# A change to a kernel

A Trainium2 kernel in raw Bass. Each change is traced through the code before it is run; then its result is given, and at the end why.

## The inputs

From the reference program:

~~~python
kernel_name = 'mk_dlrm_tower_d1_rec_r8_9a555a'
~~~

The reference program's inputs, by name, type and shape:

~~~text
r_dense_x: float32 [512, 128]
ids: int32 [512, 26]
tbl_0: float32 [125000, 128]
tbl_1: float32 [1000, 128]
tbl_2: float32 [12500, 128]
tbl_3: float32 [12500, 128]
tbl_4: float32 [1250, 128]
tbl_5: float32 [1000, 128]
tbl_6: float32 [1250, 128]
tbl_7: float32 [12500, 128]
tbl_8: float32 [1000, 128]
tbl_9: float32 [1000, 128]
tbl_10: float32 [1000, 128]
tbl_11: float32 [1250, 128]
tbl_12: float32 [1000, 128]
tbl_13: float32 [1000, 128]
tbl_14: float32 [1000, 128]
tbl_15: float32 [12500, 128]
tbl_16: float32 [1000, 128]
tbl_17: float32 [12500, 128]
tbl_18: float32 [1250, 128]
tbl_19: float32 [1000, 128]
tbl_20: float32 [1250, 128]
tbl_21: float32 [12500, 128]
tbl_22: float32 [12500, 128]
tbl_23: float32 [1250, 128]
tbl_24: float32 [1250, 128]
tbl_25: float32 [1000, 128]
W_top1: float32 [479, 512]
b_top1: float32 [512]
W_top2: float32 [512, 256]
b_top2: float32 [256]
W_top3: float32 [256, 1]
~~~

## The kernel

This version passes the check below.

~~~python
from contextlib import ExitStack
import concourse.bass as bass
from concourse import mybir
P = 128
B = 512
D = 128
NTAB = 26
F = NTAB + 1
DENSE = NTAB
PAIRS = F * (F - 1) // 2
N1, N2 = 512, 256
TILES = B // P
S = 32
SLOTS = P // S
BANK = 512
HALF = S // 2
C1, C2 = N1 // P, N2 // P
LOOKUP = [1, 5, 8, 9, 10, 12, 13, 14, 16, 19, 25]
NL = len(LOOKUP)
FULL = 10
LATER_T = 1
VOC = 1000
VC = 8
VK = VOC // VC
VM = VK // 16 * 16
VD = 3
ACHUNKS = [2, 3, 2, 2, 3] + [2] * (NL - 5)
ABEFORE = [sum(ACHUNKS[:_k]) for _k in range(NL + 1)]
AWAY = 3
RAW = 3
WARM = 12
LOC = VC // 2
ROWB = 3
RUN = 2
GATHER = [f for f in range(NTAB) if f not in LOOKUP] + LOOKUP[FULL:]
NGA = len(GATHER)
ORDER = GATHER + LOOKUP[:FULL] + [DENSE]
SLOT_OF = {f: n for n, f in enumerate(ORDER)}
GROUPS = [[4, 4, 4, 4], [4, 4, 4, 3], [4, 4, 4, 3], [4, 4, 4, 2, 1]]
GROUP_AT = [(_t, _g, sum(GROUPS[_t][:_g]), _m) for _t in range(TILES) for _g, _m in enumerate(GROUPS[_t])]
FIRST = [sum(len(_g) for _g in GROUPS[:_t]) for _t in range(TILES + 1)]
GROUPS_AFTER = {2: [0], 3: [1], 4: [2], 5: [3], 7: [4], 8: [5], 9: [6]}
DENSE_AFTER = 6
def first_tile(k):
    return 0 if k < FULL else LATER_T
FI = F - 1
GSIZE = [3, 3, 3, 3, 3, 3, 4, 4]
GFROM = [sum(GSIZE[:_g]) for _g in range(len(GSIZE))]
GPITCH = [_a + _m for _a, _m in zip(GFROM, GSIZE)]
GAT = [sum(_m * _p for _m, _p in zip(GSIZE[:_g], GPITCH)) for _g in range(len(GSIZE) + 1)]
ZC = 3
ZK = GAT[-1] // ZC
assert ZK * ZC == GAT[-1] and ZK <= P and sum(GSIZE) == FI
AHALF = 5
JPART = [0, GFROM[2], GFROM[AHALF], FI]
def pair_rows():
    row = {(a, b): a * (2 * F - a - 1) // 2 + b - a - 1 for a in range(F) for b in range(a + 1, F)}
    out = [None] * (ZC * P)
    for g, size in enumerate(GSIZE):
        for m in range(size):
            j = GFROM[g] + m + 1
            for i in range(j):
                c, n = divmod(GAT[g] + m * GPITCH[g] + i, ZK)
                out[c * P + n] = row[tuple(sorted((ORDER[i], ORDER[j])))]
    return out
def build(nc, denseT_in, ids, ids_lookup, tables, W1, W2, b1, b2w3_in, y):
    fp32 = mybir.dt.float32
    fp32r = mybir.dt.float32r
    u32 = mybir.dt.uint32
    i32 = mybir.dt.int32
    i16 = mybir.dt.int16
    ALU = mybir.AluOpType
    ACT = mybir.ActivationFunctionType
    with ExitStack() as ctx:
        def sb(name, shape, dt=fp32):
            return ctx.enter_context(nc.sbuf_tensor(name, shape, dt))
        def ps(name, shape):
            return ctx.enter_context(nc.psum_tensor(name, shape, fp32))
        def sem(name):
            return ctx.enter_context(nc.semaphore(name))
        ids_sb = sb("ids_sb", [P, TILES, NTAB], i32)
        ids_bc = sb("ids_bc", [P, NL, B], i16)
        rows = sb("rows", [P, ROWB, NGA, D])
        ident = sb("ident", [P, P])
        ident_r = sb("ident_r", [P, P], fp32r)
        vnr_i = sb("vnr_i", [P, VC], i32)
        vnr = sb("vnr", [P, VC])
        table_raw = sb("table_raw", [VK, RAW, VC, D])
        table_hi = sb("table_hi", [VK, 2, VC, D], fp32r)
        table_lo = sb("table_lo", [VK, 2, VC, D], fp32r)
        onehot = sb("onehot", [VK, 2, VC, B], fp32r)
        away = sb("away", [VK, 2, AWAY, B])
        featT = sb("featT", [P, TILES, P // RUN, F, RUN])
        denseT = sb("denseT", [P, TILES, P])
        gramT = sb("gramT", [P, FI, S])
        z = sb("z", [P, 2, GAT[-1]])
        zT = sb("zT", [P, ZC, 2, P])
        w1 = sb("w1", [P, ZC + 1, N1])
        w2 = sb("w2", [P, C1, N2])
        b1c = sb("b1c", [P, C1])
        b2w3 = sb("b2w3", [P, 2, N2])
        h1T = sb("h1T", [P, 2, C1, P])
        h2b = sb("h2b", [P, N2])
        h2w = sb("h2w", [P, N2])
        y_sb = sb("y_sb", [P, TILES])
        ps_tp = [ps(f"ps_tp{i}", [P, 4, P]) for i in range(2)]
        ps_gram = ps("ps_gram", [P, 2, BANK])
        ps_z = ps("ps_z", [P, BANK // P, P])
        ps_h1 = [ps(f"ps_h1{i}", [P, TILES, P]) for i in range(2)]
        ps_h2_bank = ps("ps_h2", [P, BANK])
        vnr_ps = ps_z[0:VK, BANK // P - 1, 0:VC]
        last_z = [ps_tp[0][:, 0, :], ps_z[:, 1, :], ps_gram[:, 0, 0:P]]
        ps_h2 = [ps_h2_bank[:, 0:N2]] * (TILES - 1) + [ps_tp[1][:, 0:2, :].rearrange("p a b -> p (a b)")]
        table_bank = [ps_gram[:, k % 2, :] for k in range(FULL)] + [ps_h2_bank]
        ids_in = sem("ids_in")
        bc_in = [sem(f"bc_in_{k}") for k in range(NL)]
        dense_in = sem("dense_in")
        dense_used = sem("dense_used")
        w1_in = sem("w1_in")
        w1_dense_in = sem("w1_dense_in")
        w2_in = sem("w2_in")
        small_in = sem("small_in")
        raw_in = [sem(f"raw_in_{i}") for i in range(RAW)]
        ident_zero = sem("ident_zero")
        ident_ready = sem("ident_ready")
        ident_r_ready = sem("ident_r_ready")
        vnr_ready = sem("vnr_ready")
        vnr_copied = sem("vnr_copied")
        rows_in = [[sem(f"rows_in_{t}_{g}") for g in range(len(GROUPS[t]))] for t in range(TILES)]
        hi_done = sem("hi_done")
        lo_done = sem("lo_done")
        onehot_dve = sem("onehot_dve")
        away_done = sem("away_done")
        warm_done = sem("warm_done")
        onehot_act = sem("onehot_act")
        table_done = sem("table_done")
        table_used = sem("table_used")
        group_done = sem("group_done")
        group_used = sem("group_used")
        gram_done = sem("gram_done")
        gramT_done = sem("gramT_done")
        z_done = sem("z_done")
        z_act = sem("z_act")
        ztp_done = sem("ztp_done")
        zT_done = sem("zT_done")
        ztp_last = sem("ztp_last")
        zT_act = sem("zT_act")
        zT_dve = sem("zT_dve")
        h1_done = sem("h1_done")
        h1_relu = sem("h1_relu")
        h2_done = sem("h2_done")
        h2_biased = sem("h2_biased")
        y_ready = sem("y_ready")
        y_out = sem("y_out")
        def square(g):
            return gramT[:, GFROM[g]:GFROM[g] + GSIZE[g], 0:GPITCH[g]]
        def packed(t, g):
            return z[:, t % 2, GAT[g]:GAT[g + 1]].rearrange("p (j i) -> p j i", i=GPITCH[g])
        def ids_of(k):
            return ids_bc[0:VK, k, first_tile(k) * P:B]
        def h1_of(t, n):
            if t < TILES - 1:
                return ps_h1[t % 2][:, n, :]
            return ps_h1[1 - n // (C1 // 2)][:, n % (C1 // 2), :]
        def spread(k):
            return ids_lookup[:, k * B:(k + 1) * B].broadcast_to([P, B])
        block = ctx.enter_context(nc.Block())
        @block.sync
        def _(sp):
            def load_table(k):
                src = tables[LOOKUP[k]].rearrange("(k c) d -> k c d", c=VC)
                if k >= RAW:
                    sp.wait_ge(hi_done, k - RAW + 1)
                    sp.wait_ge(lo_done, 2 * (k - RAW + 1))
                sp.dma_start(table_raw[0:VM, k % RAW], src[0:VM]).then_inc(raw_in[k % RAW], 16)
                sp.dma_start(table_raw[VM:VK, k % RAW], src[VM:VK]).then_inc(raw_in[k % RAW], 16)
            def spread_ids(k):
                sp.dma_start(ids_bc[:, k, :], spread(k)).then_inc(bc_in[k], 16)
            def load_w1(c):
                sp.dma_start(w1[:, c, :], W1[:, c, :]).then_inc(w1_in, 16)
            def load_w2(c):
                sp.dma_start(w2[:, 2 * c:2 * c + 2, :], W2[:, 2 * c:2 * c + 2, :]).then_inc(w2_in, 16)
            sp.dma_start(ids_sb[:, :, :], ids.rearrange("(p t) f -> p t f", t=TILES)).then_inc(ids_in, 16)
            load_table(0)
            spread_ids(1)
            load_table(1)
            spread_ids(2)
            load_table(2)
            spread_ids(3)
            load_table(3)
            spread_ids(4)
            for k in range(RAW + 1, NL):
                load_table(k)
                if k < NL - 1:
                    spread_ids(k + 1)
                if k == RAW + 1:
                    sp.dma_start(denseT[:, :, :], denseT_in.rearrange("d (t p) -> d t p", p=P)).then_inc(dense_in, 16)
                if k == RAW + 2:
                    sp.dma_start(w1[:, ZC, :], W1[:, ZC, :]).then_inc(w1_dense_in, 16)
            for c in range(ZC):
                load_w1(c)
            sp.dma_start(b1c[:, :], b1).then_inc(small_in, 16)
            for c in range(C1 // 2):
                load_w2(c)
            sp.dma_start(b2w3[:, :, :].rearrange("p a n -> p (a n)"), b2w3_in.broadcast_to([P, 2 * N2])).then_inc(small_in, 16)
            sp.wait_ge(y_ready, TILES)
            with nc.allow_non_contiguous_dma(reason="four results of a sample row are 16 bytes"):
                sp.dma_start(y.rearrange("(p t) o -> p (t o)", t=TILES), y_sb[:, :]).then_inc(y_out, 16)
            sp.wait_ge(y_out, 16)
        @block.gpsimd
        def _(pool):
            nc.gpsimd.memset(ident[:, :], 0.0).then_inc(ident_zero, 1)
            nc.gpsimd.iota(vnr_i[:, :], pattern=[[1, VC]], base=0, channel_multiplier=VC).then_inc(vnr_ready, 1)
            pool.wait_ge(ident_zero, 1)
            nc.gpsimd.affine_select(out=ident[:, :], in_=ident[:, :], compare_op=ALU.not_equal, fill=1.0,
                                    base=0, pattern=[[-1, P]], channel_multiplier=1).then_inc(ident_ready, 1)
            pool.wait_ge(ids_in, 16)
            for t in range(TILES):
                if t >= ROWB:
                    pool.wait_ge(group_done, FIRST[t - ROWB + 1])
                for g, count in enumerate(GROUPS[t]):
                    at = sum(GROUPS[t][:g])
                    for n in range(at, at + count):
                        f = GATHER[n]
                        nc.gpsimd.indirect_dma_start(
                            out=rows[:, t % ROWB, n, :], out_offset=None, in_=tables[f],
                            in_offset=bass.IndirectOffsetOnAxis(ap=ids_sb[:, t, f:f + 1].bitcast(u32), axis=0),
                        ).then_inc(rows_in[t][g], 16)
        @block.tensor
        def _(pe):
            def keep_busy(count):
                for _ in range(count):
                    nc.tensor.matmul(ps_h1[0][:, 0:ZC, :], ident_r[:, :],
                                     ident_r[:, :].rearrange("k (o p) -> k o p", o=1).broadcast_to([P, ZC, P]),
                                     start=True, stop=True)
            def lookup(k):
                if 2 <= k < FULL:
                    pe.wait_ge(table_used, k - 1)
                at = first_tile(k) * P
                pe.wait_ge(hi_done, k + 1)
                for n in range(2 * VC):
                    part, c = (n // VC, n % VC) if k == 0 else (n % 2, n // 2)
                    if c in (0, VD) and part == 0:
                        pe.wait_ge(onehot_dve, 2 * k + c // VD + 1)
                    if c == VC - ACHUNKS[k] and part == 0:
                        pe.wait_ge(onehot_act, k + 1)
                    if c in (0, LOC) and part == 1:
                        pe.wait_ge(lo_done, 2 * k + c // LOC + 1)
                    last = nc.tensor.matmul(table_bank[k][:, at:B], (table_hi, table_lo)[part][:, k % 2, c, :],
                                            onehot[:, k % 2, c, at:B], start=n == 0, stop=n == 2 * VC - 1)
                last.then_inc(table_done, 1)
            def transpose_group(n):
                t, g, at, m = GROUP_AT[n]
                if n >= 2:
                    pe.wait_ge(group_used, n - 1)
                pe.wait_ge(rows_in[t][g], 16 * m)
                for k in range(m):
                    last = nc.tensor.transpose(ps_tp[n % 2][:, k, :], rows[:, t % ROWB, at + k, :], ident[:, :])
                last.then_inc(group_done, 1)
            def gram(t, bank):
                if bank == 0:
                    pe.wait_ge(group_used, FIRST[t + 1])
                    pe.wait_ge(table_used, FULL if t < LATER_T else NL)
                    pe.wait_ge(dense_used, 1 if t == 0 else 2)
                    if t >= 1:
                        pe.wait_ge(gramT_done, t)
                for k in range(HALF):
                    for s in range(SLOTS):
                        p = s * S + bank * HALF + k
                        last = nc.tensor.matmul(ps_gram[s * S:s * S + FI, bank, k * FI:(k + 1) * FI], featT[:, t, p // RUN, 0:FI, p % RUN],
                                                featT[:, t, p // RUN, 1:F, p % RUN], start=True, stop=True, tile_position=(0, s * S))
                last.then_inc(gram_done, 1)
            def transpose_z(t):
                pe.wait_ge(z_done, t + 1)
                if t >= 1:
                    pe.wait_ge(zT_done, t)
                for c in range(ZC):
                    last = nc.tensor.transpose(ps_z[0:ZK, c, :], z[:, t % 2, c * ZK:(c + 1) * ZK], ident[:, :])
                last.then_inc(ztp_done, 1)
            def transpose_last_z(c):
                t = TILES - 1
                if c == 0:
                    pe.wait_ge(z_act, AHALF)
                else:
                    pe.wait_ge(z_done, t + c)
                if c == 1:
                    pe.wait_ge(zT_done, t)
                nc.tensor.transpose(last_z[c][0:ZK], z[:, t % 2, c * ZK:(c + 1) * ZK], ident[:, :]).then_inc(ztp_last, 1)
            def layer1_dense(t, columns=range(C1)):
                if t == 0:
                    pe.wait_ge(dense_in, 16)
                    pe.wait_ge(w1_dense_in, 16)
                elif 2 <= t < TILES - 1 or columns[-1] < C1 // 2:
                    pe.wait_ge(h1_relu, C1 * (t - 1))
                elif t == TILES - 1:
                    pe.wait_ge(h1_relu, C1 * t)
                for n in columns:
                    nc.tensor.matmul(h1_of(t, n), w1[:, ZC, n * P:(n + 1) * P], denseT[:, t, :],
                                     start=n == 0 or t == TILES - 1 and n == C1 // 2, stop=False)
            def layer1_pairs(t, c, columns=range(C1)):
                for n in columns:
                    last = nc.tensor.matmul(h1_of(t, n), w1[0:ZK, c, n * P:(n + 1) * P], zT[0:ZK, c, t % 2, :],
                                            start=False, stop=c == ZC - 1 and n == columns[-1])
                if c == ZC - 1:
                    last.then_inc(h1_done, 1)
            def pairs(t):
                if t == 0:
                    pe.wait_ge(w1_in, 16 * ZC)
                pe.wait_ge(zT_done, t + 1)
                for c in range(ZC):
                    layer1_pairs(t, c)
            def layer2(t):
                if t == 0:
                    pe.wait_ge(w2_in, 16 * C1 // 2)
                elif t < TILES - 1:
                    pe.wait_ge(y_ready, t)
                for c in range(C1):
                    pe.wait_ge(h1_relu, C1 * t + c + 1)
                    last = nc.tensor.matmul(ps_h2[t], h1T[:, t % 2, c, :], w2[:, c, :],
                                            start=c == 0 and t < TILES - 1, stop=c == C1 - 1)
                last.then_inc(h2_done, 1)
            def bias_last():
                pe.wait_ge(group_used, FIRST[TILES])
                nc.tensor.matmul(ps_h2[TILES - 1], ident[:, :], b2w3[:, 0, :], start=True, stop=False)
            pe.wait_ge(ident_r_ready, 1)
            keep_busy(WARM)
            pe.wait_ge(ident_ready, 1)
            for k in range(FULL):
                lookup(k)
                for n in GROUPS_AFTER.get(k, []):
                    transpose_group(n)
                if k == DENSE_AFTER:
                    layer1_dense(0)
            gram(0, 0)
            lookup(FULL)
            gram(0, 1)
            transpose_group(FIRST[2] - 1)
            layer1_dense(1)
            transpose_group(FIRST[2])
            transpose_z(0)
            transpose_group(FIRST[2] + 1)
            pairs(0)
            gram(1, 0)
            layer2(0)
            gram(1, 1)
            layer1_dense(2)
            transpose_group(FIRST[2] + 2)
            transpose_z(1)
            transpose_group(FIRST[2] + 3)
            pairs(1)
            gram(2, 0)
            layer2(1)
            gram(2, 1)
            layer1_dense(TILES - 1, range(C1 // 2))
            transpose_group(FIRST[3])
            transpose_group(FIRST[3] + 1)
            transpose_z(2)
            pe.wait_ge(zT_done, TILES - 1)
            for c in range(ZC):
                layer1_pairs(2, c)
                transpose_group(FIRST[3] + 2 + c)
            t = TILES - 1
            gram(t, 0)
            layer2(t - 1)
            gram(t, 1)
            layer1_dense(t, range(C1 // 2, C1))
            bias_last()
            for c in range(ZC):
                transpose_last_z(c)
                if c == 1:
                    pe.wait_ge(zT_act, 1)
                    layer1_pairs(t, 0)
            for c in range(1, ZC):
                pe.wait_ge(zT_dve, c)
                for half in range(2):
                    layer1_pairs(t, c, range(half * C1 // 2, (half + 1) * C1 // 2))
            layer2(t)
        @block.scalar
        def _(act):
            def split_hi(k):
                act.wait_ge(raw_in[k % RAW], 32 * (k // RAW + 1))
                if k >= 2:
                    act.wait_ge(table_done, k - 1)
                nc.scalar.copy(table_hi[:, k % 2], table_raw[:, k % RAW]).then_inc(hi_done, 1)
            def write_away(k):
                act.wait_ge(bc_in[k], 16)
                if k >= 2:
                    act.wait_ge(onehot_act, k - 1)
                at = first_tile(k) * P
                for a in range(ACHUNKS[k]):
                    c = VC - ACHUNKS[k] + a
                    nc.scalar.activation(away[:, k % 2, a, at:B], ids_of(k), ACT.Abs,
                                         scale=-1.0, bias=vnr[0:VK, c:c + 1]).then_inc(away_done, 1)
            def write_onehot(k):
                if k >= 2:
                    act.wait_ge(table_done, k - 1)
                at = first_tile(k) * P
                act.wait_ge(away_done, ABEFORE[k + 1])
                nc.scalar.activation(onehot[:, k % 2, VC - ACHUNKS[k]:VC, at:B], away[:, k % 2, 0:ACHUNKS[k], at:B], ACT.Relu,
                                     scale=-1.0, bias=1.0).then_inc(onehot_act, 1)
            def copy_table(k):
                t = first_tile(k)
                act.wait_ge(table_done, k + 1)
                nc.scalar.copy(featT[:, t:TILES, :, SLOT_OF[LOOKUP[k]], :].rearrange("d t p r -> d (t p) r"),
                               table_bank[k][:, t * P:B].rearrange("d (p r) -> d p r", r=RUN)).then_inc(table_used, 1)
            def copy_dense(tiles):
                act.wait_ge(dense_in, 16)
                nc.scalar.copy(featT[:, tiles, :, SLOT_OF[DENSE], :].rearrange("d t p r -> d (t p) r"),
                               denseT[:, tiles, :].rearrange("d t (p r) -> d (t p) r", r=RUN)).then_inc(dense_used, 1)
            def copy_group(n):
                t, g, at, m = GROUP_AT[n]
                act.wait_ge(group_done, n + 1)
                nc.scalar.copy(featT[:, t, :, at:at + m, :].rearrange("d p f r -> d f p r"),
                               ps_tp[n % 2][:, 0:m, :].rearrange("d f (p r) -> d f p r", r=RUN)).then_inc(group_used, 1)
            def relu1(t):
                if t == 0:
                    act.wait_ge(small_in, 32)
                for n in range(C1):
                    if n == 0:
                        act.wait_ge(h1_done, t + 1)
                    elif n == C1 // 2 and t == TILES - 1:
                        act.wait_ge(h1_done, t + 2)
                    nc.scalar.activation(h1T[:, t % 2, n, :], h1_of(t, n), ACT.Relu,
                                         bias=b1c[:, n:n + 1]).then_inc(h1_relu, 1)
            act.dma_start(ids_bc[:, 0, :], spread(0)).then_inc(bc_in[0], 16)
            act.wait_ge(vnr_copied, 1)
            nc.scalar.activation(away[:, 0, 0, 0:VC], vnr[0:VK, :], ACT.Abs).then_inc(warm_done, 1)
            act.wait_ge(warm_done, 1)
            write_away(0)
            write_onehot(0)
            split_hi(0)
            write_away(1)
            split_hi(1)
            for k in range(1, FULL):
                write_onehot(k)
                if k == FULL - 1:
                    copy_dense(slice(0, 1))
                write_away(k + 1)
                split_hi(k + 1)
                copy_table(k - 1)
                for n in GROUPS_AFTER.get(k - 1, []):
                    copy_group(n)
            write_onehot(FULL)
            copy_table(FULL - 1)
            for n in GROUPS_AFTER[FULL - 1]:
                copy_group(n)
            copy_table(FULL)
            copy_dense(slice(1, TILES))
            for n in range(FIRST[2] - 1, FIRST[2] + 2):
                copy_group(n)
            relu1(0)
            copy_group(FIRST[2] + 2)
            copy_group(FIRST[2] + 3)
            relu1(1)
            for n in range(FIRST[3], FIRST[4]):
                copy_group(n)
            relu1(2)
            t = TILES - 1
            act.wait_ge(ztp_done, t - 1)
            for g in range(AHALF):
                act.wait_ge(gramT_done, t + (1 if g < 2 else 2))
                nc.scalar.copy(packed(t, g), square(g)).then_inc(z_act, 1)
            act.wait_ge(ztp_last, 1)
            act.wait_ge(h1_done, t - 1)
            nc.scalar.copy(zT[0:ZK, 0, t % 2, :], last_z[0][0:ZK]).then_inc(zT_act, 1)
            relu1(t)
        @block.vector
        def _(dve):
            def split_lo(k, c):
                dve.wait_ge(hi_done, k + 1)
                if k >= 2:
                    dve.wait_ge(table_done, k - 1)
                nc.vector.tensor_tensor(table_lo[:, k % 2, c:c + LOC], table_raw[:, k % RAW, c:c + LOC],
                                        table_hi[:, k % 2, c:c + LOC].bitcast(fp32), ALU.subtract).then_inc(lo_done, 1)
            def write_onehot(k, c):
                dve.wait_ge(bc_in[k], 16)
                if k >= 2:
                    dve.wait_ge(table_done, k - 1)
                at = first_tile(k) * P
                end = VD if c == 0 else VC - ACHUNKS[k]
                part = [VK, end - c, B - at]
                nc.vector.tensor_tensor(
                    onehot[:, k % 2, c:end, at:B],
                    ids_of(k).rearrange("k (o b) -> k o b", o=1).broadcast_to(part),
                    vnr_ps[:, c:end].rearrange("k (c o) -> k c o", o=1).broadcast_to(part),
                    ALU.is_equal).then_inc(onehot_dve, 1)
            def table(k):
                write_onehot(k, 0)
                split_lo(k, 0)
                write_onehot(k, VD)
                split_lo(k, LOC)
            def transpose_gram(t, low=0, high=FI):
                dve.wait_ge(gram_done, 2 * (t + 1))
                if t >= 1:
                    dve.wait_ge(z_done, t)
                nc.vector.transpose(gramT[:, low:high, :],
                                    ps_gram[:, :, 0:HALF * FI].rearrange("p b (q j) -> p j b q", j=FI)[:, low:high]
                                    ).then_inc(gramT_done, 1)
            def pack_pairs(t, groups=range(len(GSIZE))):
                dve.wait_ge(gramT_done, t + (3 if t == TILES - 1 else 1))
                if t >= 2:
                    dve.wait_ge(ztp_done, t - 1)
                for g in groups:
                    last = nc.vector.tensor_copy(packed(t, g), square(g))
                last.then_inc(z_done, 1)
            def copy_zT(t):
                dve.wait_ge(ztp_done, t + 1)
                if t >= 2:
                    dve.wait_ge(h1_done, t - 1)
                nc.vector.tensor_copy(zT[0:ZK, :, t % 2, :], ps_z[0:ZK, 0:ZC, :]).then_inc(zT_done, 1)
            def copy_last_zT(c):
                t = TILES - 1
                dve.wait_ge(ztp_last, c + 1)
                dve.wait_ge(h1_done, t - 1)
                nc.vector.tensor_copy(zT[0:ZK, c, t % 2, :], last_z[c][0:ZK]).then_inc(zT_dve, 1)
            def finish(t):
                dve.wait_ge(h2_done, t + 1)
                if t == 0:
                    dve.wait_ge(small_in, 32)
                src = ps_h2[t]
                if t < TILES - 1:
                    if t >= 1:
                        dve.wait_ge(y_ready, t)
                    nc.vector.tensor_tensor(h2b[:, :], ps_h2[t], b2w3[:, 0, :], ALU.add).then_inc(h2_biased, 1)
                    dve.wait_ge(h2_biased, t + 1)
                    src = h2b[:, :]
                nc.vector.scalar_tensor_tensor(h2w[:, :], src, 0.0, b2w3[:, 1, :], op0=ALU.max, op1=ALU.mult,
                                               accum_out=y_sb[:, t:t + 1]).then_inc(y_ready, 1)
            dve.wait_ge(vnr_ready, 1)
            nc.vector.tensor_copy(vnr[:, :], vnr_i[:, :]).then_inc(vnr_copied, 1)
            nc.vector.tensor_copy(vnr_ps, vnr_i[0:VK, :]).then_inc(vnr_copied, 1)
            dve.wait_ge(ident_ready, 1)
            nc.vector.tensor_copy(ident_r[:, :], ident[:, :]).then_inc(ident_r_ready, 1)
            dve.wait_ge(vnr_copied, 2)
            write_onehot(0, 0)
            write_onehot(0, VD)
            split_lo(0, 0)
            split_lo(0, LOC)
            for k in range(1, NL):
                table(k)
            transpose_gram(0)
            pack_pairs(0)
            copy_zT(0)
            finish(0)
            transpose_gram(1)
            pack_pairs(1)
            copy_zT(1)
            finish(1)
            transpose_gram(2)
            pack_pairs(2)
            copy_zT(2)
            finish(2)
            for low, high in zip(JPART, JPART[1:]):
                transpose_gram(TILES - 1, low, high)
            pack_pairs(TILES - 1, range(AHALF, AHALF + 2))
            pack_pairs(TILES - 1, range(AHALF + 2, len(GSIZE)))
            copy_last_zT(1)
            copy_last_zT(2)
            finish(TILES - 1)
_INS = ["denseT", "ids", "ids_lookup"] + [f"tbl_{i}" for i in range(NTAB)] + ["W1", "W2", "b1", "b2w3"]
def kernel(**inputs):
    import numpy as _np
    import concourse.bacc as _bacc
    from concourse import mybir as _mybir
    from concourse.bass_utils import run_bass_kernel_spmd as _run
    a = {name: _np.ascontiguousarray(value) for name, value in inputs.items()}
    a["denseT"] = a["r_dense_x"].reshape(P, TILES, D).transpose(2, 1, 0).reshape(D, B)
    by_feature = a["ids"].reshape(P, TILES, NTAB).transpose(2, 1, 0)[_np.array(LOOKUP)]
    a["ids_lookup"] = _np.ascontiguousarray(by_feature).view(_np.int16).reshape(1, NL * B, 2)[:, :, 0]
    rows = pair_rows()
    w1 = _np.zeros(((ZC + 1) * P, N1), _np.float32)
    kept = _np.array([n for n, r in enumerate(rows) if r is not None])
    w1[kept] = a["W_top1"][_np.array([r for r in rows if r is not None])]
    w1[ZC * P:] = a["W_top1"][PAIRS:]
    a["W1"] = w1.reshape(ZC + 1, P, N1).transpose(1, 0, 2)
    a["W2"] = a["W_top2"].reshape(C1, P, N2).transpose(1, 0, 2)
    a["b1"] = a["b_top1"].reshape(C1, P).T
    a["b2w3"] = _np.concatenate([a["b_top2"], a["W_top3"][:, 0]]).reshape(1, 2 * N2)
    nc = _bacc.Bacc("TRN2", target_bir_lowering=False, num_devices=1)
    arrays, aps = {}, []
    for name in _INS:
        x = _np.ascontiguousarray(a[name])
        arrays[f"in_{name}"] = x
        aps.append(nc.dram_tensor(f"in_{name}", x.shape, _mybir.dt.from_np(x.dtype), kind="ExternalInput").ap())
    y = nc.dram_tensor("out_y", (B, 1), _mybir.dt.float32, kind="ExternalOutput").ap()
    build(nc, aps[0], aps[1], aps[2], aps[3:3 + NTAB], *aps[3 + NTAB:], y)
    r = _run(nc, [arrays], core_ids=[0])
    return r.results[0]["out_y"]
~~~

## The check

Each version is built for the chip and then run in the instruction-level simulator with its race detector on. The run must end, and the outputs must be finite and agree with the reference within bounds. A version can fail by a data race, a semaphore race, a deadlock, NaN or inf, wrong values, a read of memory that it has not written, or a refusal by the build. The simulator fills memory that was never written with NaN and refuses most reads of bytes that still belong to an earlier tile.

## Change 1, to the kernel above

~~~diff
--- before.py
+++ after.py
@@ -28,7 +28,8 @@
 ABEFORE = [sum(ACHUNKS[:_k]) for _k in range(NL + 1)]
 AWAY = 3
 RAW = 3
-WARM = 12
+WARM = [5, 12]
+IDP = 32
 LOC = VC // 2
 ROWB = 3
 RUN = 2
@@ -78,8 +79,11 @@
             return ctx.enter_context(nc.psum_tensor(name, shape, fp32))
         def sem(name):
             return ctx.enter_context(nc.semaphore(name))
-        ids_sb = sb("ids_sb", [P, TILES, NTAB], i32)
-        ids_bc = sb("ids_bc", [P, NL, B], i16)
+        ids_sb = sb("ids_sb", [P, TILES, IDP], i32)
+        ids_row = sb("ids_row", [1, B], i16)
+        ids_row_f = sb("ids_row_f", [1, B], mybir.dt.float16)
+        ones_f = sb("ones_f", [1, P], mybir.dt.float16)
+        ids_bc = sb("ids_bc", [P, NL - 1, B], i16)
         rows = sb("rows", [P, ROWB, NGA, D])
         ident = sb("ident", [P, P])
         ident_r = sb("ident_r", [P, P], fp32r)
@@ -109,11 +113,18 @@
         ps_h1 = [ps(f"ps_h1{i}", [P, TILES, P]) for i in range(2)]
         ps_h2_bank = ps("ps_h2", [P, BANK])
         vnr_ps = ps_z[0:VK, BANK // P - 1, 0:VC]
+        ids_ps = ps_h2_bank[0:VK, :]
         last_z = [ps_tp[0][:, 0, :], ps_z[:, 1, :], ps_gram[:, 0, 0:P]]
         ps_h2 = [ps_h2_bank[:, 0:N2]] * (TILES - 1) + [ps_tp[1][:, 0:2, :].rearrange("p a b -> p (a b)")]
         table_bank = [ps_gram[:, k % 2, :] for k in range(FULL)] + [ps_h2_bank]
         ids_in = sem("ids_in")
-        bc_in = [sem(f"bc_in_{k}") for k in range(NL)]
+        row_in = sem("row_in")
+        row_cast = sem("row_cast")
+        ones_ready = sem("ones_ready")
+        ids_spread = sem("ids_spread")
+        raw_first = sem("raw_first")
+        hi_first = sem("hi_first")
+        bc_in = [sem(f"bc_in_{k}") for k in range(1, NL)]
         dense_in = sem("dense_in")
         dense_used = sem("dense_used")
         w1_in = sem("w1_in")
@@ -157,7 +168,9 @@
         def packed(t, g):
             return z[:, t % 2, GAT[g]:GAT[g + 1]].rearrange("p (j i) -> p j i", i=GPITCH[g])
         def ids_of(k):
-            return ids_bc[0:VK, k, first_tile(k) * P:B]
+            if k == 0:
+                return ids_ps
+            return ids_bc[0:VK, k - 1, first_tile(k) * P:B]
         def h1_of(t, n):
             if t < TILES - 1:
                 return ps_h1[t % 2][:, n, :]
@@ -169,18 +182,27 @@
         def _(sp):
             def load_table(k):
                 src = tables[LOOKUP[k]].rearrange("(k c) d -> k c d", c=VC)
+                if k == 0:
+                    h = slice(0, LOC)
+                    sp.dma_start(table_raw[0:VM, 0, h], src[0:VM, h]).then_inc(raw_first, 16)
+                    sp.dma_start(table_raw[VM:VK, 0, h], src[VM:VK, h]).then_inc(raw_first, 16)
+                    h = slice(LOC, VC)
+                    sp.dma_start(table_raw[0:VM, 0, h], src[0:VM, h]).then_inc(raw_in[0], 16)
+                    sp.dma_start(table_raw[VM:VK, 0, h], src[VM:VK, h]).then_inc(raw_in[0], 16)
+                    return
                 if k >= RAW:
                     sp.wait_ge(hi_done, k - RAW + 1)
                     sp.wait_ge(lo_done, 2 * (k - RAW + 1))
                 sp.dma_start(table_raw[0:VM, k % RAW], src[0:VM]).then_inc(raw_in[k % RAW], 16)
                 sp.dma_start(table_raw[VM:VK, k % RAW], src[VM:VK]).then_inc(raw_in[k % RAW], 16)
             def spread_ids(k):
-                sp.dma_start(ids_bc[:, k, :], spread(k)).then_inc(bc_in[k], 16)
+                sp.dma_start(ids_bc[:, k - 1, :], spread(k)).then_inc(bc_in[k - 1], 16)
             def load_w1(c):
                 sp.dma_start(w1[:, c, :], W1[:, c, :]).then_inc(w1_in, 16)
             def load_w2(c):
                 sp.dma_start(w2[:, 2 * c:2 * c + 2, :], W2[:, 2 * c:2 * c + 2, :]).then_inc(w2_in, 16)
-            sp.dma_start(ids_sb[:, :, :], ids.rearrange("(p t) f -> p t f", t=TILES)).then_inc(ids_in, 16)
+            sp.dma_start(ids_sb[:, :, :], ids).then_inc(ids_in, 16)
+            sp.wait_ge(ids_in, 16)
             load_table(0)
             spread_ids(1)
             load_table(1)
@@ -210,6 +232,7 @@
         @block.gpsimd
         def _(pool):
             nc.gpsimd.memset(ident[:, :], 0.0).then_inc(ident_zero, 1)
+            nc.gpsimd.memset(ones_f[:, :], 1.0).then_inc(ones_ready, 1)
             nc.gpsimd.iota(vnr_i[:, :], pattern=[[1, VC]], base=0, channel_multiplier=VC).then_inc(vnr_ready, 1)
             pool.wait_ge(ident_zero, 1)
             nc.gpsimd.affine_select(out=ident[:, :], in_=ident[:, :], compare_op=ALU.not_equal, fill=1.0,
@@ -237,9 +260,11 @@
                 if 2 <= k < FULL:
                     pe.wait_ge(table_used, k - 1)
                 at = first_tile(k) * P
-                pe.wait_ge(hi_done, k + 1)
+                pe.wait_ge(*((hi_first, 1) if k == 0 else (hi_done, k + 1)))
                 for n in range(2 * VC):
                     part, c = (n // VC, n % VC) if k == 0 else (n % 2, n // 2)
+                    if k == 0 and n == LOC:
+                        pe.wait_ge(hi_done, 1)
                     if c in (0, VD) and part == 0:
                         pe.wait_ge(onehot_dve, 2 * k + c // VD + 1)
                     if c == VC - ACHUNKS[k] and part == 0:
@@ -323,7 +348,11 @@
                 pe.wait_ge(group_used, FIRST[TILES])
                 nc.tensor.matmul(ps_h2[TILES - 1], ident[:, :], b2w3[:, 0, :], start=True, stop=False)
             pe.wait_ge(ident_r_ready, 1)
-            keep_busy(WARM)
+            keep_busy(WARM[0])
+            pe.wait_ge(ones_ready, 1)
+            pe.wait_ge(row_cast, 1)
+            nc.tensor.matmul(ids_ps, ones_f[:, 0:VK], ids_row_f[:, :], start=True, stop=True).then_inc(ids_spread, 1)
+            keep_busy(WARM[1])
             pe.wait_ge(ident_ready, 1)
             for k in range(FULL):
                 lookup(k)
@@ -378,12 +407,21 @@
         @block.scalar
         def _(act):
             def split_hi(k):
+                if k == 0:
+                    act.wait_ge(raw_first, 32)
+                    nc.scalar.copy(table_hi[:, 0, 0:LOC], table_raw[:, 0, 0:LOC]).then_inc(hi_first, 1)
+                    act.wait_ge(raw_in[0], 32)
+                    nc.scalar.copy(table_hi[:, 0, LOC:VC], table_raw[:, 0, LOC:VC]).then_inc(hi_done, 1)
+                    return
                 act.wait_ge(raw_in[k % RAW], 32 * (k // RAW + 1))
                 if k >= 2:
                     act.wait_ge(table_done, k - 1)
                 nc.scalar.copy(table_hi[:, k % 2], table_raw[:, k % RAW]).then_inc(hi_done, 1)
             def write_away(k):
-                act.wait_ge(bc_in[k], 16)
+                if k == 0:
+                    act.wait_ge(ids_spread, 1)
+                else:
+                    act.wait_ge(bc_in[k - 1], 16)
                 if k >= 2:
                     act.wait_ge(onehot_act, k - 1)
                 at = first_tile(k) * P
@@ -422,7 +460,7 @@
                         act.wait_ge(h1_done, t + 2)
                     nc.scalar.activation(h1T[:, t % 2, n, :], h1_of(t, n), ACT.Relu,
                                          bias=b1c[:, n:n + 1]).then_inc(h1_relu, 1)
-            act.dma_start(ids_bc[:, 0, :], spread(0)).then_inc(bc_in[0], 16)
+            act.dma_start(ids_row[:, :], ids_lookup[:, 0:B]).then_inc(row_in, 16)
             act.wait_ge(vnr_copied, 1)
             nc.scalar.activation(away[:, 0, 0, 0:VC], vnr[0:VK, :], ACT.Abs).then_inc(warm_done, 1)
             act.wait_ge(warm_done, 1)
@@ -467,13 +505,16 @@
         @block.vector
         def _(dve):
             def split_lo(k, c):
-                dve.wait_ge(hi_done, k + 1)
+                dve.wait_ge(*((hi_first, 1) if k == 0 and c == 0 else (hi_done, k + 1)))
                 if k >= 2:
                     dve.wait_ge(table_done, k - 1)
                 nc.vector.tensor_tensor(table_lo[:, k % 2, c:c + LOC], table_raw[:, k % RAW, c:c + LOC],
                                         table_hi[:, k % 2, c:c + LOC].bitcast(fp32), ALU.subtract).then_inc(lo_done, 1)
             def write_onehot(k, c):
-                dve.wait_ge(bc_in[k], 16)
+                if k == 0:
+                    dve.wait_ge(ids_spread, 1)
+                else:
+                    dve.wait_ge(bc_in[k - 1], 16)
                 if k >= 2:
                     dve.wait_ge(table_done, k - 1)
                 at = first_tile(k) * P
@@ -482,7 +523,7 @@
                 nc.vector.tensor_tensor(
                     onehot[:, k % 2, c:end, at:B],
                     ids_of(k).rearrange("k (o b) -> k o b", o=1).broadcast_to(part),
-                    vnr_ps[:, c:end].rearrange("k (c o) -> k c o", o=1).broadcast_to(part),
+                    (vnr[0:VK] if k == 0 else vnr_ps)[:, c:end].rearrange("k (c o) -> k c o", o=1).broadcast_to(part),
                     ALU.is_equal).then_inc(onehot_dve, 1)
             def table(k):
                 write_onehot(k, 0)
@@ -531,6 +572,8 @@
             nc.vector.tensor_copy(vnr_ps, vnr_i[0:VK, :]).then_inc(vnr_copied, 1)
             dve.wait_ge(ident_ready, 1)
             nc.vector.tensor_copy(ident_r[:, :], ident[:, :]).then_inc(ident_r_ready, 1)
+            dve.wait_ge(row_in, 16)
+            nc.vector.tensor_copy(ids_row_f[:, :], ids_row[:, :]).then_inc(row_cast, 1)
             dve.wait_ge(vnr_copied, 2)
             write_onehot(0, 0)
             write_onehot(0, VD)
@@ -565,8 +608,11 @@
     from concourse.bass_utils import run_bass_kernel_spmd as _run
     a = {name: _np.ascontiguousarray(value) for name, value in inputs.items()}
     a["denseT"] = a["r_dense_x"].reshape(P, TILES, D).transpose(2, 1, 0).reshape(D, B)
+    padded = _np.zeros((P, TILES, IDP), a["ids"].dtype)
+    padded[:, :, :NTAB] = a["ids"].reshape(P, TILES, NTAB)
     by_feature = a["ids"].reshape(P, TILES, NTAB).transpose(2, 1, 0)[_np.array(LOOKUP)]
     a["ids_lookup"] = _np.ascontiguousarray(by_feature).view(_np.int16).reshape(1, NL * B, 2)[:, :, 0]
+    a["ids"] = padded
     rows = pair_rows()
     w1 = _np.zeros(((ZC + 1) * P, N1), _np.float32)
     kept = _np.array([n for n, r in enumerate(rows) if r is not None])
~~~

### Trace

1. Hunks in order.
   - `WARM = [5, 12]`, `IDP = 32`.
   - SBUF: `ids_sb` becomes [128,4,32]; `ids_row`, `ids_row_f` and `ones_f` are new; `ids_bc` shrinks to NL-1 = 10 rows.
   - PSUM: `ids_ps` is a view of `ps_h2_bank`, partitions 0-124, all 512 columns.
   - Semaphores: `row_in`, `row_cast`, `ones_ready`, `ids_spread`, `raw_first` and `hi_first` are new; `bc_in` is indexed k-1.
   - `ids_of(0)` returns PSUM.
   - SP: table 0 loads in two halves; the ids load is whole and is waited on.
   - Pool: memset of `ones_f`.
   - PE: waits in `lookup(0)`, plus an fp16 broadcast matmul between two warm-ups.
   - ACT: `split_hi(0)` in halves, a new wait in `write_away(0)`, a row DMA.
   - DVE: waits, `vnr` in place of `vnr_ps` for k = 0, a cast.
   - Host: padded ids.

2. Host side. `padded` is (128,4,32), and `by_feature` is taken from `a["ids"]` before `a["ids"] = padded`. The DRAM tensor is therefore [128,4,32], and `sp.dma_start(ids_sb[:, :, :], ids)` matches in shape. The gather reads `ids_sb[:, t, f:f + 1]` with f below 26, so padding is never an index. Values are unchanged.

3. `bc_in` indices. The list has 10 entries. `spread_ids(1)` uses row 0 and semaphore 0. In the loop, k = 4 calls `spread_ids(5)` and k = 9 calls `spread_ids(10)`, giving row 9 and semaphore 9. Readers use `ids_bc[0:VK, k - 1, ...]` and `bc_in[k - 1]`. First, middle and last agree, and each semaphore gets one DMA of 16.

4. Does splitting table 0 break the ring of three? `raw_first` gets 16+16 and is waited at 32. `raw_in[0]` gets 16+16 from the second half, so it still reads 32 before table 3 takes it to 64. `load_table(3)` waits for `hi_done` 1 and `lo_done` 2. `hi_done` 1 comes from the second ACT copy, behind the first in a strict FIFO. `split_lo(0,0)` waits for `hi_first`, so `lo_done` 2 also implies the first copy finished. The overwrite of raw slot 0 is ordered, and the two `raw_in[0]` rounds cannot mix.

5. PE in `lookup(0)`: n = 0..7 is part 0. n = 0 has `hi_first` 1 and `onehot_dve` 1; n = 3 waits `onehot_dve` 2; n = 4 waits `hi_done` 1; n = 6 = VC-2 waits `onehot_act` 1. n = 8 and n = 12 wait `lo_done` 1 and 2. Hi chunks 0-3 come from the first copy and 4-7 from the second. DVE's `split_lo(0, LOC)` falls to `hi_done` 1, as it needs.

6. Broadcast matmul: `ones_f[:, 0:VK]` is [1,125], the moving row is [1,512], and the output is [125,512] fp32, one full bank. K = 1 at partition 0, both operands fp16. Ids are below 1000, exact in fp16, and 1.0 × id is exact. `ones_f` is written by Pool under `ones_ready`; `ids_row_f` by DVE under `row_cast`; `ids_row` by the ACT DMA under `row_in` 16. Every operand has a writer that is waited for.

7. Is there a wait cycle? PE needs `ident_r_ready`, `ones_ready` and `row_cast`. DVE reaches the cast after `vnr_ready`, `ident_ready` (Pool, no dependency on others) and `row_in` (the first ACT command). ACT then waits `vnr_copied` and `ids_spread`. SP waits only for its own ids DMA. The chain runs forward from Pool and DMA to DVE, then PE, then ACT and DVE. No cycle.

8. Operands of `write_onehot(0, c)`: in0 is `ids_ps` broadcast, in PSUM; in1 would have been `vnr_ps`, also PSUM. The Trainium skill's PSUM page says a second PSUM tensor input reads as zeros on VectorE, so this matters. The line `(vnr[0:VK] if k == 0 else vnr_ps)` makes in1 SBUF, written under `vnr_copied`, with DVE waiting for 2. For k ≥ 1 the ids are SBUF and only `vnr_ps` is PSUM. ACT reads PSUM with a SBUF bias, which is legal.

9. Reuse of `ps_h2_bank`. Its next writer is `lookup(FULL)`, in columns 128-511. DVE's reads of `ids_ps` are finished when `onehot_dve` reaches 2, and ACT's when `away_done` 2 lets `write_onehot(0)` raise `onehot_act` to 1. PE waited for both in `lookup(0)`. The first matmul of `lookup(FULL)` has `start=True`, so the ids left there are not added. Warm-ups write `ps_h1[0]`, another bank.

10. Do two engines touch the ids bank at once? After `ids_spread` 1, ACT runs `write_away(0)`, two activations of 512 columns, and DVE runs `write_onehot(0, 0)` and `write_onehot(0, VD)`, each 3×512 elements. No semaphore stands between them, and both read partitions 0-124 of one bank. The Trainium skill's PSUM page says that on hardware an ACT read and a DVE read of one bank and quadrant raise a collision and return bad data. On the chip this is a real hazard. Whether the simulator's detector counts two reads is not settled by the printed lines: no bytes are written in that window, so as an ordering of values there is nothing to lose. The suspicion stays open as the one way to fail.

11. Space. Growth is 96 + 1024 + 1024 + 256 - 1024 = 1376 bytes per partition. A total from the shapes is about 199.8 thousand bytes, against about 208 KiB usable. PSUM gains no tensor. It fits by more than 12 KiB.

12. Neighbours. ACT's warm activation writes `away` slot 0 and is followed by `warm_done`. DVE's cast stands between `ident_r` and the `vnr_copied` 2 wait and touches only the row buffers. `ids_row_f` and `ones_f` are written once and never reused.

13. Weighing. Indices, semaphore counts, values, space and operand rules all close. The riskiest new access is the shared `ids_ps` read. Against the PE it is closed by the `onehot_dve` and `onehot_act` waits in `lookup(0)`. Between ACT and DVE it is open as a bank conflict of two reads. A detector that needs a write in the pair would let it through; one that models the chip's bank rule in full would report B first. The forecast leans to a pass, with B as the only serious alternative.

Verdict before the run: it passes the check (chance of passing: 60 in 100).

### Result

The version failed with a data race.

~~~text
PsumBankConflict: PSUM bank conflict (core 0): Activation READ(ps_h2) and the earlier DVE READ(ps_h2) both use PSUM bank 7, partitions 0-31, and nothing orders them: the earlier instruction is DVE instruction #6 and engine Activation is only synchronized with DVE instructions through #4.
Prior Instruction I-1562 : DVE TensorTensor wait:S[ids_spread]>=1 out=[dt.float32r@onehot_set+1536:[[8192, 125], [1, 1536]]] in=[dt.float32@ps_h2_set:[[512, 125], [0, 3], [1, 512]], dt.float32@vnr_set+3:[[8, 125], [1, 3], [0, 512]]] op=AluOpType.is_equal  update:S[onehot_dve]++1
Current Instruction I-1346 : ACT Activation wait:S[ids_spread]>=1 out=[dt.float32@away_set:[[3072, 125], [1, 512]]] in=[dt.float32@ps_h2_set:[[512, 125], [1, 512]], dt.float32@vnr_set+6:[[8, 125], [1, 1]], -1, 0] func=ActivationFunctionType.Abs  update:S[away_done]++1
~~~

## Trying a fix

Step 10 found this fault: `ps_h2` bank 7 is read by Activation in `write_away(0)` and by DVE #6, `write_onehot(0, VD)`, while Activation knows DVE only through #4, the cast. A repair can order the readers; `onehot_dve` 2 covers DVE #5 and #6.

~~~diff
--- before.py
+++ after.py
@@ -421,4 +421,5 @@
                 if k == 0:
                     act.wait_ge(ids_spread, 1)
+                    act.wait_ge(onehot_dve, 2)
                 else:
                     act.wait_ge(bc_in[k - 1], 16)
~~~

Both ACT reads of `ids_ps` now follow both DVE reads. Those DVE instructions need only `ids_spread` and `vnr_copied`, so no cycle arises. The third `onehot_dve` increment follows the counted two on DVE. `lookup(0)` already holds PE behind both readers before `lookup(FULL)` writes the bank. The remaining risk is another fault hidden behind the first, for instance in the cast, the fp16 matmul or the split loads; their counts and values appear to close. Chance of passing: 88 in 100.

The patched version passed the check.

The run confirms that the wait for `onehot_dve` 2 orders the readers and that no further fault stops the check; the patched version was not run on a chip. The patch cures the fault. It gives up the overlap of `write_away(0)` with DVE's two one-hot writes and keeps the rest of the change. DVE could instead wait for `away_done` 2 before `write_onehot(0, 0)`, which no run tested.

## Why change 1 failed

The Trainium skill's PSUM page gives the rule: two engines may not use one bank and quadrant together, read against read included. Before the change `ids_of(0)` lay in SBUF, and of ACT and DVE only DVE read `vnr_ps`. A chip would be harmed whenever the two reads overlap: that page measures an error status and mostly wrong data for colliding readers. This kernel was not run on one.

The trace in hindsight. Step 10 found the pair and the missing order, then gave it away with "no bytes are written in that window, so as an ordering of values there is nothing to lose". That contradicts the PSUM page the step had just cited, where colliding reads return wrong data although nobody writes. Step 13 then leaned to a pass on the chance of a detector that "needs a write in the pair", although no printed line says that the detector passes over two reads.

The printed code was enough: both sides wait for `ids_spread` 1, both take `ids_of(0)`, and no wait puts one reader behind the other. Steps 7 and 9 show where a repair fits: all that DVE's two reads need from ACT is the row DMA, which ACT issues before its first wait, and PE is behind both readers before it writes the bank again. Step 7's "SP waits only for its own ids DMA" is true only of the start: `load_table(3)` and the later loads also wait for `hi_done` and `lo_done`, which closes no cycle. Steps 3 to 5 and the space total of step 11 hold on recount.

To carry over. When a change moves an operand from SBUF to PSUM, list every engine that accesses its bank and require an order, separate banks or separate quadrants for each pair of accesses by two different engines among TensorE, ScalarE and VectorE, even where both only read. One producer's semaphore released to both readers orders neither against the other.
